# A change to a kernel

A Trainium2 kernel in raw Bass. Each change is traced through the code before it is run; then its result is given, and at the end why.

## The inputs

From the reference program:

~~~python
kernel_name = 'mk_sandwich_d1_jaxref_r4_1c79d3'
~~~

The reference program's inputs, by name, type and shape:

~~~text
L0_attn_hidden_states: float32 [4, 1024, 256]
L0_attn_Wq: float32 [256, 256]
L0_attn_Wk: float32 [256, 256]
L0_attn_fc1_w: float32 [16, 1]
L0_attn_fc1_b: float32 [16]
L0_attn_fc2_w: float32 [256, 16]
L0_attn_fc2_b: float32 [256]
L0_ffn_gate_w: float32 [256, 8]
L0_ffn_gate_b: float32 [8]
L0_ffn_w1: float32 [8, 256, 1024]
L0_ffn_b1: float32 [8, 1024]
L0_ffn_w2: float32 [8, 1024, 256]
L0_ffn_b2: float32 [8, 256]
~~~

## The kernel

This version passes the check below. Parts that the changes do not touch are left out, as marked.

~~~python
from contextlib import ExitStack
import numpy as np
import concourse.bass as bass
from concourse import mybir
F32 = mybir.dt.float32
F32R = mybir.dt.float32r
BF16 = mybir.dt.bfloat16
I32 = mybir.dt.int32
U32 = mybir.dt.uint32
ALU = mybir.AluOpType
ACT = mybir.ActivationFunctionType
AX_X = mybir.AxisListType.X
P = 128
EPS = 1e-5
RSQRT_MAGIC = float(0x5F3759DF)
MASKED = -1e30
B, L, D = 4, 1024, 256
NT = B * L
KC = D // P
TB = L // P
TT = NT // P
INNER = 16
HK = INNER + 1
HID = 64
NE, F = 8, 1024
FC = F // P
TM = 256
TPE = NT // TM
MAXG = 2 * NT // TM + NE
SG = 4
STEPS = TT // SG
PAIRS = STEPS // 2
REGION = NT + TM
XW = D + 4
ONE = 1
C_END, C_TILES, C_ROW = 0, NE, 2 * NE
TAB = MAXG + 2 * TPE + 1
C_ALL = C_ROW + TAB
BATCH_SENT = 2 * TB * 16
SENT_FIRST = TB
RSQRT_LINKS = 10
LN1_LINKS = 1 + RSQRT_LINKS
ROPE_LINKS = 3
HID_LINKS = 3
MID_LINKS = RSQRT_LINKS + 1 + 1 + RSQRT_LINKS
FIRST = 6
ROUTE_LINKS = 11
def hold(eng, sem, value, passed):
    eng.wait_ge(sem, value)
    eng.sem_inc(passed, 1)
class Chain:
    def __init__(self, eng, sem, done, links, passed=None):
        self.eng, self.sem, self.done, self.links, self.n, self.passed = eng, sem, done, links, 0, passed
# ... lines 54 to 59 left out
    def end(self):
        assert self.n == self.links, (self.n, self.links)
def rsqrt(ch, out, var, work):
    dve = ch.eng
    v, y, t = work
    ch(dve.tensor_scalar(v, var, EPS, None, ALU.add))
    ch(dve.tensor_scalar(y.bitcast(I32), v.bitcast(I32), -0.5, RSQRT_MAGIC, ALU.mult, ALU.add))
    ch(dve.tensor_tensor(t, y, y, ALU.mult))
    ch(dve.tensor_tensor(t, t, v, ALU.mult))
    ch(dve.tensor_scalar(out, t, 0.375, -1.25, ALU.mult, ALU.add))
    ch(dve.tensor_tensor(t, t, out, ALU.mult))
    ch(dve.scalar_tensor_tensor(out=y, in0=t, scalar=1.875, in1=y, op0=ALU.add, op1=ALU.mult))
    ch(dve.tensor_tensor(t, y, y, ALU.mult))
    ch(dve.scalar_tensor_tensor(out=t, in0=t, scalar=-0.5, in1=v, op0=ALU.mult, op1=ALU.mult))
    ch(dve.scalar_tensor_tensor(out=out, in0=t, scalar=1.5, in1=y, op0=ALU.add, op1=ALU.mult))
def build(nc, x_in, wqT, wkT, fc1_w, fc1_b, fc2_wT, fc2_b, low_rows, gate_w, gate_b, w1, b1T, w2, b2,
# ... lines 76 to 78 left out
    sorted_x = nc.dram_tensor("sorted_x", [NE * REGION, XW], F32).ap()
    sum_y = nc.dram_tensor("sum_y", [NT + TM, D], F32).ap()
    with ExitStack() as ctx:
        def sb(name, shape, dt, c=ctx):
            return c.enter_context(nc.sbuf_tensor(name, shape, dt))
        def sem(name, c=ctx):
            return c.enter_context(nc.semaphore(name))
        x_all = sb("x_all", [P, TT, D], F32)
        attn_shift = sb("attn_shift", [P, TT], F32)
        ident = sb("ident", [P, P], F32)
        b2_all = sb("b2_all", [P, NE, D], F32)
        b1_all = sb("b1_all", [P, NE, FC], F32)
# ... lines 91 to 99 left out
        xt = sb("xt", [P, TM // P, XW], F32)
# ... lines 101 to 105 left out
        passed = sem("passed")
# ... lines 107 to 120 left out
        def split_on_act(act, e, par, loads):
            if type(e) is not int or e > 0:
                act.wait_ge(b1_taken, e)
            act.wait_ge(weights_in[par], loads * 32)
            act.activation(w_hi[par][:, 0, :], w_stage[par][:, 0, :], ACT.Copy).then_inc(w_hi_ready[0], 1)
            act.activation(b1_now[par][:], b1_all[:, bass.ds(e, 1), :].rearrange("p e c -> p (e c)"),
                           ACT.Copy).then_inc(b1_taken, 1)
        def split_on_dve(dve, e, par, loads):
            dve.wait_ge(weights_in[par], loads * 32)
            dve.tensor_copy(w_hi[par][:, 1, :], w_stage[par][:, 1, :]).then_inc(w_hi_ready[1], 1)
            low_part(dve, e, par, 0)
        with ExitStack() as actx:
            def sa(name, shape, dt):
                return sb(name, shape, dt, actx)
            def pa(name, shape, dt):
                return actx.enter_context(nc.psum_tensor(name, shape, dt))
            def sm(name):
                return sem(name, actx)
# ... lines 139 to 146 left out
            fc1w = sa("fc1w", [P, INNER], F32)
            fc1b = sa("fc1b", [P, INNER], F32)
            fc2 = sa("fc2", [P, D], F32)
            fc2_hi = sa("fc2_hi", [P, D], F32R)
            fc2_parts = sa("fc2_parts", [P, D], F32R)
            lowrow = sa("lowrow", [P, 1], F32)
            gatew = sa("gatew", [P, KC, NE], F32)
            gateb = sa("gateb", [NE, 1], F32)
# ... lines 155 to 157 left out
            fill = sa("fill", [P, TM // P, XW], F32)
            fill_i = sa("fill_i", [P, TM // P], I32)
            stats = sa("stats", [P, TB, 6], F32)
            mv = sa("mv", [P, TB, 2], F32)
            rstd = sa("rstd", [P, TB], F32)
            shift = sa("shift", [P, TB], F32)
            nwork = sa("nwork", [P, 3, TB], F32)
            xn = sa("xn", [P, TB, D], F32)
            xT_hi = sa("xT_hi", [P, KC, L], F32R)
            xT_lo = sa("xT_lo", [P, KC, L], F32R)
# ... lines 168 to 171 left out
            probs = sa("probs", [P, L], BF16)
            osum = sa("osum", [P, TB], F32)
            hid16 = sa("hid16", [P, TB, INNER], F32)
            hid = sa("hid", [P, TB, HID], F32)
            hidT = sa("hidT", [P, TB // 2, P], F32R)
            mstats = sa("mstats", [P, TB, 6], F32)
            mmv = sa("mmv", [P, TB, 2], F32)
            mrstd = sa("mrstd", [P, 2, TB], F32)
            mshift = sa("mshift", [P, TB], F32)
            mwork = sa("mwork", [P, 3, TB], F32)
            x3T = sa("x3T", [P, KC, L], F32)
            wqk = x3T[:].rearrange("p k n -> p (k n)")[:, 0:KC * 2 * D].rearrange("p (k i d) -> p k i d", k=KC, i=2)
# ... lines 184 to 209 left out
            pWord = pP[0:1, 0, 0:P]
            pRank = pP[:, 1, 0:TB * NE]
            pTot = pP[:, 1, TB * NE:2 * TB * NE]
            x_first = [sm("x_first0"), sm("x_first1")]
            x_second = sm("x_second")
            x_rest = sm("x_rest")
            ident_in = sm("ident_in")
# ... lines 217 to 234 left out
            summed = sm("summed")
            mid_link = sm("mid_link")
            hid_link = sm("hid_link")
            attn_measured = sm("attn_measured")
            attn_aggregated = sm("attn_aggregated")
            hid_ready = sm("hid_ready")
            hid_turned = sm("hid_turned")
            hidT_ready = sm("hidT_ready")
# ... lines 243 to 267 left out
            CONSTS = 6 + 12
            with nc.Block() as block:
# ... lines 270 to 338 left out
                def _(act):
                    act.sem_inc(gexp_ready, ONE)
                    def norm_x(b):
                        act.wait_ge(xn_stats, b + 1)
                        act.wait_ge(xn_turned, b * 4)
                        for t in range(TB):
                            act.activation(xn[:, t, :], x_all[:, b * TB + t, :], ACT.Identity, bias=shift[:, t:t + 1],
                                           scale=rstd[:, t:t + 1]).then_inc(xn_ready, 1)
                    def turn_hi(b):
                        act.wait_ge(projected, b * 8)
                        for n in range(2 * KC):
# ... lines 350 to 360 left out
                    def sum_exps(b, tiles):
                        act.wait_ge(hid_ready, b + ONE)
                        for t in tiles:
                            act.wait_ge(scored, b * TB + t + 1)
                            act.wait_ge(summed, b * TB + t)
                            n = (t + 1) * P
                            act.activation(probs[:, 0:n],
                                           pS[:, 2 * (t % 2):2 * (t % 2) + 2, :].rearrange("p b n -> p (b n)")[:, 0:n],
                                           ACT.Exp, scale=1.0 / D ** 0.5,
                                           accum_out=osum[:, t:t + 1]).then_inc(summed, 1)
                    def take_hid(c):
                        act.wait_ge(hid_turned, c + 1 + ONE)
                        act.activation(hidT[:].rearrange("p g n -> p (g n)"), pT[:, 0, :],
                                       ACT.Copy).then_inc(hidT_ready, 1)
                    def norm_x3(c):
                        act.wait_ge(x3_stats, c + 1)
                        act.wait_ge(rows_left, c + ONE)
                        for h in range(2):
                            for t in range(4 * h, 4 * h + 4):
                                act.activation(xrow[:, t, 0:D], x_all[:, c * TB + t, :], ACT.Identity,
                                               bias=mshift[:, t:t + 1],
                                               scale=mrstd[:, 1, t:t + 1]).then_inc(x3_ready, 1)
                            for k in range(KC):
                                act.wait_ge(x3_turned, c * 4 + KC * h + k + 1)
                                act.activation(x3T[:, k, h * 512:(h + 1) * 512], pT[:, k, :],
# ... lines 386 to 396 left out
                    take_qk(0, 0)
                    act.wait_ge(consts_in, 16 * CONSTS)
                    split_on_act(act, 0, 0, 1)
                    sum_exps(0, range(TB))
                    with act.Fori(0, B - 1) as j:
                        take_hid(j)
                        norm_x(j + 1)
# ... lines 404 to 414 left out
                def _(pe):
# ... lines 416 to 426 left out
                            mm.then_inc(xn_turned, 1)
                    def project(b, routed):
                        pe.wait_ge(ranks_read, routed + ONE)
                        for n in range(8):
                            h, i, m = n // 4, (n // 2) % 2, n % 2
                            pe.wait_ge(xT_ready, b * 4 + 2 * (h + 1))
                            if n >= 2:
                                pe.wait_ge(qk_ready, b * 8 + n - 1)
                            tok = slice(h * 512, (h + 1) * 512)
                            mo = slice(m * P, (m + 1) * P)
                            for k in range(KC):
                                for w, x in ((wqk_lo, xT_hi), (wqk_hi, xT_hi), (wqk_hi, xT_lo)):
                                    mm = pe.matmul(pP[:, n % 2, :], w[:, k, i, mo], x[:, k, tok],
                                                   start=(k == 0 and w is wqk_lo), stop=(k == KC - 1 and x is xT_lo))
                            mm.then_inc(projected, 1)
                    def score(b, tiles):
                        pe.wait_ge(attn_added, b * TB)
                        for t in tiles:
                            if t == tiles[0]:
                                pe.wait_ge(roped, 2 * b + (1 if tiles[-1] < TB // 2 else 2))
                            if t >= 2:
                                pe.wait_ge(summed, b * TB + t - 1)
                            keys = (t + 1) * P
                            for a in range(0, keys, 512):
                                n = min(512, keys - a)
                                bank = pS[:, 2 * (t % 2) + a // 512, :]
                                last = a + n == keys
                                for m in range(KC):
                                    mm = pe.matmul(bank[:, 0:n], qkr[:, 0, m, t * P:(t + 1) * P],
                                                   qkr[:, 1, m, a:a + n], start=(m == 0), stop=(m == KC - 1 and not last))
                                if last:
                                    mm = pe.matmul(bank[:, n - P:n], identb[:], mask[:], start=False, stop=True)
                            mm.then_inc(scored, 1)
                    def attention_mlp(c):
                        pe.wait_ge(hid_ready, c + 1 + ONE)
                        for g in range(TB // 2):
                            mm = pe.transpose(pT[:, 0, g * P:(g + 1) * P],
                                              hid[:, 2 * g:2 * g + 2, :].rearrange("p t h -> p (t h)"), ident[:])
                        mm.then_inc(hid_turned, 1)
                        pe.wait_ge(hidT_ready, c + 1)
                        pe.wait_ge(summed, (c + 1) * TB)
                        for g in range(TB // 2):
                            for j in range(2):
                                rows = slice(HID * j, HID * j + 3 * HK)
                                mm = pe.matmul(pA[:, 4 * j + g, :], hidT[rows, g, :], fc2_parts[rows, :],
                                               start=True, stop=True)
                            if g % 2 == 1:
                                mm.then_inc(mlp_done, 1)
                    def gate(c, fronts):
                        for h in range(2):
                            for k in range(KC):
# ... lines 478 to 506 left out
                    project(0, 0)
                    pe.wait_ge(tables_in, 64)
                    pe.wait_ge(pool_set, 8)
                    pe.wait_ge(set_up, 8)
                    score(0, range(TB // 2))
                    score(0, range(TB // 2, TB))
                    with pe.Fori(0, B - 1) as j:
                        attention_mlp(j)
                        turn_x(j + 1)
                        project(j + 1, j)
# ... lines 517 to 526 left out
                def _(dve):
                    dve.sem_inc(hid_ready, ONE)
                    dve.sem_inc(ranks_read, ONE)
                    def measure_x(b, tiles=range(TB)):
                        for t in tiles:
                            s = dve.bn_stats(stats[:, t, :], x_all[:, b * TB + t, :])
                        if tiles[-1] == TB - 1:
                            s.then_inc(x_measured, 1)
                    def scale_x(b):
                        hold(dve, x_measured, b + 1, passed)
                        ch = Chain(dve, ln1_link, b, LN1_LINKS, passed)
                        for t in range(TB):
                            s = dve.bn_aggr(mv[:, t, :], stats[:, t, :])
                        ch(s)
                        dve.wait_ge(xn_ready, b * TB)
                        rsqrt(ch, rstd[:], mv[:, :, 1], [nwork[:, i, :] for i in range(3)])
                        dve.scalar_tensor_tensor(out=shift[:], in0=mv[:, :, 0], scalar=-1.0, in1=rstd[:],
                                                 op0=ALU.mult, op1=ALU.mult).then_inc(xn_stats, 1)
                        ch.end()
                    def turn_lo(b, pieces=range(2 * KC)):
                        for n in pieces:
                            h, k = n // KC, n % KC
                            dve.wait_ge(xT_hi_ready, b * 4 + n + 1)
                            tok = slice(h * 512, (h + 1) * 512)
                            dve.tensor_tensor(xT_lo[:, k, tok], pT[:, n % 2, :], xT_hi[:, k, tok].bitcast(F32),
                                              ALU.subtract).then_inc(xT_ready, 1)
                    def rope(call, b, taken, n0, n1):
                        dve.wait_ge(qk_ready, taken)
                        dve.wait_ge(scored, b * TB)
                        n = n1 - n0
                        co = cos_sb[:, n0:n1].rearrange("p (o n) -> p o n", o=1).to_broadcast([P, 2, n])
                        si = sin_sb[:, n0:n1].rearrange("p (o n) -> p o n", o=1).to_broadcast([P, 2, n])
                        ch = Chain(dve, rope_link, call, ROPE_LINKS)
                        for m, op in ((0, ALU.subtract), (1, ALU.add)):
                            dve.tensor_tensor(rope_a[:, :, 0:n], qk[:, :, m, n0:n1], co, ALU.mult)
                            ch(dve.tensor_tensor(rope_b[:, :, 0:n], qk[:, :, 1 - m, n0:n1], si, ALU.mult))
                            last = dve.tensor_tensor(qkr[:, :, m, n0:n1], rope_a[:, :, 0:n], rope_b[:, :, 0:n], op)
                            if m == 0:
                                ch(last)
                        ch.end()
                        last.then_inc(roped, 2 * n // L)
                    def hidden(c):
                        dve.wait_ge(summed, (c + 1) * TB)
                        dve.wait_ge(hid_turned, c + ONE)
                        ch = Chain(dve, hid_link, c, HID_LINKS)
                        ch(dve.tensor_tensor(hid16[:], osum[:].rearrange("p (t o) -> p t o", o=1).to_broadcast([P, TB, INNER]),
                                             fc1w[:].rearrange("p (o i) -> p o i", o=1).to_broadcast([P, TB, INNER]),
                                             ALU.mult))
                        ch(dve.tensor_tensor(hid16[:], hid16[:],
                                             fc1b[:].rearrange("p (o i) -> p o i", o=1).to_broadcast([P, TB, INNER]),
                                             ALU.add))
                        hi, lo, hi2 = (hid[:, :, HK * i:HK * i + INNER].bitcast(F32R) for i in range(3))
                        dve.tensor_scalar(hi2, hid16[:], 0.0, None, ALU.max)
                        ch(dve.tensor_scalar(hi, hid16[:], 0.0, None, ALU.max))
                        dve.scalar_tensor_tensor(out=lo, in0=hid16[:], scalar=0.0, in1=hi.bitcast(F32),
                                                 op0=ALU.max, op1=ALU.subtract).then_inc(hid_ready, 1)
                        ch.end()
                    def stats_attn(c):
                        for g in range(TB // 2):
                            if g % 2 == 0:
                                dve.wait_ge(mlp_done, c * (TB // 4) + g // 2 + 1)
                            for j in range(2):
                                s = dve.bn_stats(mstats[:, 2 * g + j, :], pA[:, 4 * j + g, :])
                        s.then_inc(attn_measured, 1)
                    def aggregate():
                        for t in range(TB):
                            s = dve.bn_aggr(mmv[:, t, :], mstats[:, t, :])
                        return s
                    def aggregate_attn(c):
                        hold(dve, attn_measured, c + 1, passed)
                        aggregate().then_inc(attn_aggregated, 1)
                    def mid(c):
                        work = [mwork[:, i, :] for i in range(3)]
                        ch = Chain(dve, mid_link, c, MID_LINKS, passed)
                        dve.wait_ge(attn_aggregated, c + 1)
                        rsqrt(ch, mrstd[:, 0, :], mmv[:, :, 1], work)
                        dve.scalar_tensor_tensor(out=attn_shift[:, bass.ds(c * TB, TB)], in0=mmv[:, :, 0], scalar=-1.0,
                                                 in1=mrstd[:, 0, :], op0=ALU.mult, op1=ALU.mult)
                        for t in range(TB):
                            xt = x_all[:, c * TB + t, :]
                            s = dve.scalar_tensor_tensor(out=xt, in0=pA[:, 4 * (t % 2) + t // 2, :],
                                                         scalar=mrstd[:, 0, t:t + 1], in1=xt,
                                                         op0=ALU.mult, op1=ALU.add).then_inc(attn_added, 1)
                        hold(dve, attn_added, (c + 1) * TB, passed)
                        for t in range(TB):
                            s = dve.bn_stats(mstats[:, t, :], x_all[:, c * TB + t, :])
                        ch(s, own=True)
                        ch(aggregate())
                        rsqrt(ch, mrstd[:, 1, :], mmv[:, :, 1], work)
                        dve.wait_ge(x3_ready, c * TB)
                        dve.scalar_tensor_tensor(out=mshift[:], in0=mmv[:, :, 0], scalar=-1.0, in1=mrstd[:, 1, :],
                                                 op0=ALU.mult, op1=ALU.mult).then_inc(x3_stats, 1)
                        ch.end()
                    def route(c):
                        ch = Chain(dve, route_link, c, ROUTE_LINKS, passed)
# ... lines 622 to 659 left out
                        dve.tensor_tensor(xrow[:, :, D + 3], gexp[:], xrow[:, :, D + 2],
                                          ALU.mult).then_inc(rows_ready, 1)
                        ch.end()
                    def steer_table():
                        n = [0]
                        def ch(ins):
                            n[0] += 1
                            ins.then_inc(steer_link, 1)
                            dve.wait_ge(steer_link, n[0])
                        end, count, tiles, incl, base, keep = (cnt[:, i, 0:NE] for i in range(6))
                        ch(dve.tensor_copy(end, carry[:, :, TB]))
                        dve.tensor_copy(steer[:, C_END:C_END + NE], end[0:1, :]).then_inc(ends_ready, 1)
                        done = gm[:, 4, :]
                        dve.tensor_scalar(done, carry[:, :, 0], -float(TM), None, ALU.add)
                        dve.memset(keep, 1.0)
                        ch(dve.scalar_tensor_tensor(out=count, in0=iota_e[:], scalar=-float(REGION), in1=end,
                                                    op0=ALU.mult, op1=ALU.add))
                        ch(dve.tensor_scalar(cnt_i[:, 0, :], count, float(TM - 1), None, ALU.add))
                        ch(dve.tensor_scalar(cnt_i[:, 1, :], cnt_i[:, 0, :], int(np.log2(TM)), None,
                                             ALU.arith_shift_right))
                        ch(dve.tensor_copy(tiles, cnt_i[:, 1, :]))
                        ch(dve.tensor_tensor_scan(incl, keep, tiles, 0.0, ALU.mult, ALU.add))
                        ch(dve.tensor_tensor(base, incl, tiles, ALU.subtract))
                        dve.scalar_tensor_tensor(out=steer[:, C_TILES:C_TILES + NE], in0=base[0:1, :], scalar=32.0,
                                                 in1=tiles[0:1, :], op0=ALU.mult, op1=ALU.add)
                        g = ids[:, 0:1]
                        mine, row, late, tmp = (gm[:, i, :] for i in range(4))
                        dve.tensor_scalar(mine, base, g, None, ALU.is_le)
                        ch(dve.tensor_scalar(tmp, base, g, None, ALU.subtract))
                        dve.scalar_tensor_tensor(out=mine, in0=incl, scalar=g, in1=mine, op0=ALU.is_gt, op1=ALU.mult)
                        ch(dve.tensor_scalar(tmp, tmp, -float(TM), None, ALU.mult))
                        ch(dve.scalar_tensor_tensor(out=row, in0=iota_e[:], scalar=float(REGION), in1=tmp,
                                                    op0=ALU.mult, op1=ALU.add))
                        ch(dve.tensor_tensor(late, row, done, ALU.is_gt))
                        ch(dve.scalar_tensor_tensor(out=row, in0=row, scalar=2.0, in1=late, op0=ALU.mult, op1=ALU.add))
                        ch(dve.tensor_tensor(row, row, mine, ALU.mult))
                        ch(dve.tensor_reduce(gcol[:, 0:2], gm[:, 0:2, :], AX_X, ALU.add))
                        dve.tensor_scalar(gcol[:, 2:3], gcol[:, 0:1], -1.0, 1.0, ALU.mult, ALU.add)
                        ch(dve.tensor_scalar(gcol[:, 3:4], end[:, 0:1], 2.0, 1.0, ALU.mult, ALU.add))
                        dve.scalar_tensor_tensor(out=gword[:], in0=gcol[:, 2:3], scalar=gcol[:, 3:4],
                                                 in1=gcol[:, 1:2], op0=ALU.mult, op1=ALU.add).then_inc(words_ready, 1)
                        dve.wait_ge(words_turned, 1)
                        dve.tensor_copy(steer[:, C_ROW:C_ROW + TAB], pWord[:, 0:TAB]).then_inc(steer_ready, 1)
# ... lines 703 to 712 left out
                    for i in range(0, 3, 2):
                        at = HK * i + INNER
                        dve.tensor_scalar(hid[:, :, at], hid[:, :, HID - 1], 1.0, None, ALU.add)
                    dve.tensor_copy(ids[:], ids_i[:])
                    dve.memset(scan_keep[:], 1.0)
                    dve.tensor_copy(iota_e[:], iota_i[:]).then_inc(set_up, 1)
                    dve.wait_ge(set_up, 3)
# ... lines 720 to 726 left out
                    dve.wait_ge(tables_in, 64)
                    rope(0, 0, 4, 0, L // 2)
                    dve.wait_ge(consts_in, 16 * CONSTS)
                    for j in range(2):
                        rows = slice(HID * j, HID * j + 3 * HK)
                        dve.tensor_copy(fc2_hi[rows, :], fc2[rows, :]).then_inc(set_up, 1)
                    dve.wait_ge(set_up, 6)
                    for j in range(2):
                        rows = slice(HID * j, HID * j + 3 * HK)
                        dve.scalar_tensor_tensor(out=fc2_parts[rows, :], in0=fc2_hi[rows, :].bitcast(F32),
                                                 scalar=lowrow[rows, 0:1], in1=fc2[rows, :],
                                                 op0=ALU.mult, op1=ALU.add).then_inc(set_up, 1)
                    rope(1, 0, 8, L // 2, L)
                    split_on_dve(dve, 0, 0, 1)
                    dve.wait_ge(x_rest, 16 * (B - 2))
                    def batch(j, more):
                        hidden(j)
                        if more:
                            measure_x(j + 2)
                        stats_attn(j)
                        turn_lo(j + 1, range(0, 2))
                        aggregate_attn(j)
                        turn_lo(j + 1, range(2, 4))
                        mid(j)
                        rope(j + 2, j + 1, (j + 2) * 8, 0, L)
                        if more:
                            scale_x(j + 2)
                        route(j)
                    with dve.Fori(0, B - 2) as j:
                        batch(j, True)
                    batch(B - 2, False)
                    hidden(B - 1)
                    stats_attn(B - 1)
                    aggregate_attn(B - 1)
                    mid(B - 1)
                    route(B - 1)
                    steer_table()
        y_sum = [sb(f"y_sum{s}", [P, SG, D], F32) for s in range(2)]
# ... lines 765 to 768 left out
        with ExitStack() as ectx:
            def se(name, shape, dt):
                return sb(name, shape, dt, ectx)
            def pe_sum(name, shape, dt):
                return ectx.enter_context(nc.psum_tensor(name, shape, dt))
            def sm(name):
                return sem(name, ectx)
# ... lines 776 to 807 left out
            TAG_LINKS = 4
# ... lines 809 to 881 left out
                    def turn_hi(g):
                        act.wait_ge(tile_turned, g + 1)
                        act.activation(xeT_hi[:], pX[:], ACT.Copy).then_inc(xeT_hi_ready, 1)
# ... lines 885 to 942 left out
                    def turn_lo(g):
                        dve.wait_ge(xeT_hi_ready, g + 1)
                        dve.tensor_tensor(xeT_lo[:], pX[:], xeT_hi[:].bitcast(F32), ALU.subtract).then_inc(xeT_ready, 1)
                        dve.wait_ge(tile_in, 16 * (g + 1))
                        dve.tensor_copy(tag[:], xt[:, :, D:XW]).then_inc(tag_saved, 1)
# ... lines 948 to 982 left out
        with ExitStack() as octx:
            def so(name, shape, dt):
                return sb(name, shape, dt, octx)
            def sm(name):
                return sem(name, octx)
# ... lines 988 to 998 left out
            last_normed = sm("last_normed")
            last_ready = sm("last_ready")
            stored = sm("stored")
            OUT_LINKS = 3 + RSQRT_LINKS
            out_tiles = out_rows.rearrange("(t p) d -> p t d", p=P)
            def residual(eng, s, normed, count, done):
                eng.wait_ge(normed, count)
                eng.tensor_tensor(z[s][:], z[s][:], x_all[:, s * SG:(s + 1) * SG, :], ALU.add).then_inc(done, 1)
            with nc.Block() as block:
# ... lines 1008 to 1019 left out
                def _(dve):
                    for v in range(PAIRS):
# ... lines 1022 to 1029 left out
                            last = dve.bn_aggr(fmv[:, t, :], fstats[:, t, :])
                        ch(last)
                        rsqrt(ch, frstd[:, two], fmv[:, :, 1], [fwork[:, i, :] for i in range(3)])
                        ch(dve.scalar_tensor_tensor(out=fshift[:, two], in0=fmv[:, :, 0], scalar=-1.0,
                                                    in1=frstd[:, two], op0=ALU.mult, op1=ALU.mult))
                        ch.end()
                        dve.tensor_tensor(fshift[:, two], fshift[:, two], attn_shift[:, two], ALU.add).then_inc(out_stats, 1)
                    s = STEPS - 1
                    dve.wait_ge(out_stats, PAIRS)
                    for t in range(SG):
# ... lines 1040 to 1055 left out
                def _(pool):
                    for s in range(STEPS - 1):
                        residual(pool, s, out_normed, s + 1, out_ready)
def low_rows():
    at = np.arange(P) % HID // HK
# ... lines 1061 to 1064 left out
    row, col = np.arange(P)[:, None], np.arange(P)[None, :]
# ... lines 1066 to 1072 left out
def kernel(**inputs):
# ... lines 1074 to 1095 left out
    args = [nc.dram_tensor(k, v.shape, mybir.dt.from_np(v.dtype), kind="ExternalInput").ap() for k, v in arrays.items()]
    args.append(nc.dram_tensor("out", [B, L, D], F32, kind="ExternalOutput").ap())
# ... lines 1098 to 1101 left out
~~~

## The check

Each version is built for the chip and then run in the instruction-level simulator with its race detector on. The run must end, and the outputs must be finite and agree with the reference within bounds. A version can fail by a data race, a semaphore race, a deadlock, NaN or inf, wrong values, a read of memory that it has not written, or a refusal by the build. The simulator fills memory that was never written with NaN and refuses most reads of bytes that still belong to an earlier tile. The race detector takes semaphore waits and drains, with what follows from them, as order. Queue order serves between TensorE's matmuls and transposes, except in the row-tile case below; on another engine it does not order a compute instruction's write after an earlier compute instruction's read, whatever the distance. It also counts as data races, when nothing orders them, two engines on one PSUM bank and 32-partition quadrant, reads included; two matmuls from different row tiles of one tiling mode into one bank and quadrant; and two Pool instructions in which different Q7 cores both read or both write the same 16 partitions, the cores being counted from each operand's start partition. A wait on an engine's compute instruction covers its earlier compute instructions. Most reads of SBUF or PSUM bytes last written under another tensor's name are refused, padding included.

## Change 1, to the kernel above

~~~diff
--- before.py
+++ after.py
@@ -21,6 +21,7 @@
 TT = NT // P
 INNER = 16
 HK = INNER + 1
+HQ = INNER + 2
 HID = 64
 NE, F = 8, 1024
 FC = F // P
@@ -42,7 +43,7 @@
 LN1_LINKS = 1 + RSQRT_LINKS
 ROPE_LINKS = 3
 HID_LINKS = 3
-MID_LINKS = RSQRT_LINKS + 1 + 1 + RSQRT_LINKS
+MID_LINKS = 2 + RSQRT_LINKS + 1 + 1 + RSQRT_LINKS
 FIRST = 6
 ROUTE_LINKS = 11
 def hold(eng, sem, value, passed):
@@ -62,7 +63,7 @@
 def rsqrt(ch, out, var, work):
     dve = ch.eng
     v, y, t = work
-    ch(dve.tensor_scalar(v, var, EPS, None, ALU.add))
+    ch(dve.tensor_scalar(v, var, 0.0, EPS, ALU.max, ALU.add))
     ch(dve.tensor_scalar(y.bitcast(I32), v.bitcast(I32), -0.5, RSQRT_MAGIC, ALU.mult, ALU.add))
     ch(dve.tensor_tensor(t, y, y, ALU.mult))
     ch(dve.tensor_tensor(t, t, v, ALU.mult))
@@ -84,7 +85,6 @@
         def sem(name, c=ctx):
             return c.enter_context(nc.semaphore(name))
         x_all = sb("x_all", [P, TT, D], F32)
-        attn_shift = sb("attn_shift", [P, TT], F32)
         ident = sb("ident", [P, P], F32)
         b2_all = sb("b2_all", [P, NE, D], F32)
         b1_all = sb("b1_all", [P, NE, FC], F32)
@@ -147,7 +147,14 @@
             fc1w = sa("fc1w", [P, INNER], F32)
             fc1b = sa("fc1b", [P, INNER], F32)
             fc2 = sa("fc2", [P, D], F32)
+            fc2_stats = sa("fc2_stats", [P, 6], F32)
+            fc2_mv = sa("fc2_mv", [P, 2], F32)
+            fc2c = sa("fc2c", [P, D], F32)
             fc2_hi = sa("fc2_hi", [P, D], F32R)
+            fc2T = sa("fc2T", [P, KC, 3 * HK], F32)
+            gram = sa("gram", [P, HQ], F32)
+            gram_hi = sa("gram_hi", [P, HQ], F32R)
+            gram_parts = sa("gram_parts", [P, HQ], F32R)
             fc2_parts = sa("fc2_parts", [P, D], F32R)
             lowrow = sa("lowrow", [P, 1], F32)
             gatew = sa("gatew", [P, KC, NE], F32)
@@ -158,10 +165,10 @@
             fill = sa("fill", [P, TM // P, XW], F32)
             fill_i = sa("fill_i", [P, TM // P], I32)
             stats = sa("stats", [P, TB, 6], F32)
-            mv = sa("mv", [P, TB, 2], F32)
-            rstd = sa("rstd", [P, TB], F32)
-            shift = sa("shift", [P, TB], F32)
-            nwork = sa("nwork", [P, 3, TB], F32)
+            mv = sa("mv", [P, 2 * TB, 2], F32)
+            rstd = sa("rstd", [P, 2 * TB], F32)
+            shift = sa("shift", [P, 2 * TB], F32)
+            nwork = sa("nwork", [P, 3, 2 * TB], F32)
             xn = sa("xn", [P, TB, D], F32)
             xT_hi = sa("xT_hi", [P, KC, L], F32R)
             xT_lo = sa("xT_lo", [P, KC, L], F32R)
@@ -172,12 +179,13 @@
             probs = sa("probs", [P, L], BF16)
             osum = sa("osum", [P, TB], F32)
             hid16 = sa("hid16", [P, TB, INNER], F32)
+            hid1 = sa("hid1", [P, TB, HK], F32)
             hid = sa("hid", [P, TB, HID], F32)
             hidT = sa("hidT", [P, TB // 2, P], F32R)
             mstats = sa("mstats", [P, TB, 6], F32)
-            mmv = sa("mmv", [P, TB, 2], F32)
-            mrstd = sa("mrstd", [P, 2, TB], F32)
-            mshift = sa("mshift", [P, TB], F32)
+            quad = sa("quad", [P, TB, HK], F32)
+            attn_var = sa("attn_var", [P, TB], F32)
+            attn_rstd = sa("attn_rstd", [P, TB], F32)
             mwork = sa("mwork", [P, 3, TB], F32)
             x3T = sa("x3T", [P, KC, L], F32)
             wqk = x3T[:].rearrange("p k n -> p (k n)")[:, 0:KC * 2 * D].rearrange("p (k i d) -> p k i d", k=KC, i=2)
@@ -210,6 +218,9 @@
             pWord = pP[0:1, 0, 0:P]
             pRank = pP[:, 1, 0:TB * NE]
             pTot = pP[:, 1, TB * NE:2 * TB * NE]
+            pQuad = pP[:, :, 256:256 + TB // 2 * HQ]
+            pFc2T = pT[:, 0, 0:KC * 3 * HK]
+            pGram = pT[:, 1, 0:HQ]
             x_first = [sm("x_first0"), sm("x_first1")]
             x_second = sm("x_second")
             x_rest = sm("x_rest")
@@ -235,8 +246,14 @@
             summed = sm("summed")
             mid_link = sm("mid_link")
             hid_link = sm("hid_link")
-            attn_measured = sm("attn_measured")
-            attn_aggregated = sm("attn_aggregated")
+            fc2_link = sm("fc2_link")
+            fc2_ready = sm("fc2_ready")
+            fc2_turned = sm("fc2_turned")
+            fc2T_ready = sm("fc2T_ready")
+            gram_done = sm("gram_done")
+            gram_ready = sm("gram_ready")
+            quad_done = sm("quad_done")
+            quad_read = sm("quad_read")
             hid_ready = sm("hid_ready")
             hid_turned = sm("hid_turned")
             hidT_ready = sm("hidT_ready")
@@ -342,8 +359,9 @@
                         act.wait_ge(xn_stats, b + 1)
                         act.wait_ge(xn_turned, b * 4)
                         for t in range(TB):
-                            act.activation(xn[:, t, :], x_all[:, b * TB + t, :], ACT.Identity, bias=shift[:, t:t + 1],
-                                           scale=rstd[:, t:t + 1]).then_inc(xn_ready, 1)
+                            act.activation(xn[:, t, :], x_all[:, b * TB + t, :], ACT.Identity,
+                                           bias=shift[:, TB + t:TB + t + 1],
+                                           scale=rstd[:, TB + t:TB + t + 1]).then_inc(xn_ready, 1)
                     def turn_hi(b):
                         act.wait_ge(projected, b * 8)
                         for n in range(2 * KC):
@@ -378,8 +396,8 @@
                         for h in range(2):
                             for t in range(4 * h, 4 * h + 4):
                                 act.activation(xrow[:, t, 0:D], x_all[:, c * TB + t, :], ACT.Identity,
-                                               bias=mshift[:, t:t + 1],
-                                               scale=mrstd[:, 1, t:t + 1]).then_inc(x3_ready, 1)
+                                               bias=shift[:, t:t + 1],
+                                               scale=rstd[:, t:t + 1]).then_inc(x3_ready, 1)
                             for k in range(KC):
                                 act.wait_ge(x3_turned, c * 4 + KC * h + k + 1)
                                 act.activation(x3T[:, k, h * 512:(h + 1) * 512], pT[:, k, :],
@@ -397,7 +415,10 @@
                     take_qk(0, 0)
                     act.wait_ge(consts_in, 16 * CONSTS)
                     split_on_act(act, 0, 0, 1)
-                    sum_exps(0, range(TB))
+                    sum_exps(0, range(TB // 2))
+                    act.wait_ge(fc2_turned, 1)
+                    act.activation(fc2T[:].rearrange("p k r -> p (k r)"), pFc2T, ACT.Copy).then_inc(fc2T_ready, 1)
+                    sum_exps(0, range(TB // 2, TB))
                     with act.Fori(0, B - 1) as j:
                         take_hid(j)
                         norm_x(j + 1)
@@ -427,6 +448,7 @@
                             mm.then_inc(xn_turned, 1)
                     def project(b, routed):
                         pe.wait_ge(ranks_read, routed + ONE)
+                        pe.wait_ge(quad_read, routed + ONE + (0 if type(b) is int and b == 0 else 1))
                         for n in range(8):
                             h, i, m = n // 4, (n // 2) % 2, n % 2
                             pe.wait_ge(xT_ready, b * 4 + 2 * (h + 1))
@@ -459,19 +481,40 @@
                             mm.then_inc(scored, 1)
                     def attention_mlp(c):
                         pe.wait_ge(hid_ready, c + 1 + ONE)
+                        if type(c) is not int:
+                            pe.wait_ge(gram_ready, 2 * 4)
                         for g in range(TB // 2):
                             mm = pe.transpose(pT[:, 0, g * P:(g + 1) * P],
                                               hid[:, 2 * g:2 * g + 2, :].rearrange("p t h -> p (t h)"), ident[:])
                         mm.then_inc(hid_turned, 1)
                         pe.wait_ge(hidT_ready, c + 1)
+                        for g in range(TB // 2):
+                            for j in range(2):
+                                rows = slice(HID * j, HID * j + 3 * HK)
+                                at = g * HQ
+                                mm = pe.matmul(pQuad[:, j, at:at + HQ], hidT[rows, g, :], gram_parts[rows, :],
+                                               start=True, stop=True)
+                        mm.then_inc(quad_done, 1)
                         pe.wait_ge(summed, (c + 1) * TB)
                         for g in range(TB // 2):
                             for j in range(2):
                                 rows = slice(HID * j, HID * j + 3 * HK)
                                 mm = pe.matmul(pA[:, 4 * j + g, :], hidT[rows, g, :], fc2_parts[rows, :],
                                                start=True, stop=True)
-                            if g % 2 == 1:
-                                mm.then_inc(mlp_done, 1)
+                        mm.then_inc(mlp_done, 1)
+                    def turn_fc2():
+                        pe.wait_ge(fc2_ready, 2)
+                        for k in range(KC):
+                            mm = pe.transpose(pFc2T[:, k * 3 * HK:(k + 1) * 3 * HK], fc2c[0:3 * HK, k * P:(k + 1) * P],
+                                              ident[0:3 * HK, 0:3 * HK])
+                        mm.then_inc(fc2_turned, 1)
+                    def square_fc2():
+                        pe.wait_ge(fc2T_ready, 1)
+                        for j in range(2):
+                            for k in range(KC):
+                                mm = pe.matmul(pGram[HID * j:HID * j + 3 * HK, :], fc2T[:, k, :], fc2T[:, k, 0:HQ],
+                                               start=(k == 0), stop=(k == KC - 1))
+                        mm.then_inc(gram_done, 1)
                     def gate(c, fronts):
                         for h in range(2):
                             for k in range(KC):
@@ -507,9 +550,11 @@
                     project(0, 0)
                     pe.wait_ge(tables_in, 64)
                     pe.wait_ge(pool_set, 8)
-                    pe.wait_ge(set_up, 8)
+                    pe.wait_ge(set_up, 4)
                     score(0, range(TB // 2))
+                    turn_fc2()
                     score(0, range(TB // 2, TB))
+                    square_fc2()
                     with pe.Fori(0, B - 1) as j:
                         attention_mlp(j)
                         turn_x(j + 1)
@@ -527,20 +572,24 @@
                 def _(dve):
                     dve.sem_inc(hid_ready, ONE)
                     dve.sem_inc(ranks_read, ONE)
+                    dve.sem_inc(quad_read, ONE)
                     def measure_x(b, tiles=range(TB)):
                         for t in tiles:
                             s = dve.bn_stats(stats[:, t, :], x_all[:, b * TB + t, :])
                         if tiles[-1] == TB - 1:
                             s.then_inc(x_measured, 1)
+                    def aggregate_x():
+                        for t in range(TB):
+                            s = dve.bn_aggr(mv[:, TB + t, :], stats[:, t, :])
+                        return s
                     def scale_x(b):
                         hold(dve, x_measured, b + 1, passed)
                         ch = Chain(dve, ln1_link, b, LN1_LINKS, passed)
-                        for t in range(TB):
-                            s = dve.bn_aggr(mv[:, t, :], stats[:, t, :])
-                        ch(s)
+                        ch(aggregate_x())
                         dve.wait_ge(xn_ready, b * TB)
-                        rsqrt(ch, rstd[:], mv[:, :, 1], [nwork[:, i, :] for i in range(3)])
-                        dve.scalar_tensor_tensor(out=shift[:], in0=mv[:, :, 0], scalar=-1.0, in1=rstd[:],
+                        at = slice(TB, 2 * TB)
+                        rsqrt(ch, rstd[:, at], mv[:, at, 1], [nwork[:, i, at] for i in range(3)])
+                        dve.scalar_tensor_tensor(out=shift[:, at], in0=mv[:, at, 0], scalar=-1.0, in1=rstd[:, at],
                                                  op0=ALU.mult, op1=ALU.mult).then_inc(xn_stats, 1)
                         ch.end()
                     def turn_lo(b, pieces=range(2 * KC)):
@@ -578,44 +627,46 @@
                         hi, lo, hi2 = (hid[:, :, HK * i:HK * i + INNER].bitcast(F32R) for i in range(3))
                         dve.tensor_scalar(hi2, hid16[:], 0.0, None, ALU.max)
                         ch(dve.tensor_scalar(hi, hid16[:], 0.0, None, ALU.max))
+                        dve.tensor_scalar(hid1[:, :, 0:INNER], hid16[:], 0.0, None, ALU.max)
                         dve.scalar_tensor_tensor(out=lo, in0=hid16[:], scalar=0.0, in1=hi.bitcast(F32),
                                                  op0=ALU.max, op1=ALU.subtract).then_inc(hid_ready, 1)
                         ch.end()
-                    def stats_attn(c):
-                        for g in range(TB // 2):
-                            if g % 2 == 0:
-                                dve.wait_ge(mlp_done, c * (TB // 4) + g // 2 + 1)
-                            for j in range(2):
-                                s = dve.bn_stats(mstats[:, 2 * g + j, :], pA[:, 4 * j + g, :])
-                        s.then_inc(attn_measured, 1)
-                    def aggregate():
-                        for t in range(TB):
-                            s = dve.bn_aggr(mmv[:, t, :], mstats[:, t, :])
-                        return s
-                    def aggregate_attn(c):
-                        hold(dve, attn_measured, c + 1, passed)
-                        aggregate().then_inc(attn_aggregated, 1)
-                    def mid(c):
-                        work = [mwork[:, i, :] for i in range(3)]
+                    def mid(c, more):
                         ch = Chain(dve, mid_link, c, MID_LINKS, passed)
-                        dve.wait_ge(attn_aggregated, c + 1)
-                        rsqrt(ch, mrstd[:, 0, :], mmv[:, :, 1], work)
-                        dve.scalar_tensor_tensor(out=attn_shift[:, bass.ds(c * TB, TB)], in0=mmv[:, :, 0], scalar=-1.0,
-                                                 in1=mrstd[:, 0, :], op0=ALU.mult, op1=ALU.mult)
+                        dve.wait_ge(hid_ready, c + 1 + ONE)
+                        hold(dve, quad_done, c + 1, passed)
+                        ch(dve.tensor_tensor(quad[:].rearrange("p (g j) k -> p g j k", j=2),
+                                             pQuad.rearrange("p j (g k) -> p g j k", k=HQ)[:, :, :, 0:HK],
+                                             hid1[:].rearrange("p (g j) k -> p g j k", j=2), ALU.mult))
+                        dve.sem_inc(quad_read, 1)
+                        ch(dve.tensor_reduce(attn_var[:], quad[:], AX_X, ALU.add))
+                        rsqrt(ch, attn_rstd[:], attn_var[:], [mwork[:, i, :] for i in range(3)])
+                        hold(dve, mlp_done, c + 1, passed)
                         for t in range(TB):
                             xt = x_all[:, c * TB + t, :]
                             s = dve.scalar_tensor_tensor(out=xt, in0=pA[:, 4 * (t % 2) + t // 2, :],
-                                                         scalar=mrstd[:, 0, t:t + 1], in1=xt,
+                                                         scalar=attn_rstd[:, t:t + 1], in1=xt,
                                                          op0=ALU.mult, op1=ALU.add).then_inc(attn_added, 1)
                         hold(dve, attn_added, (c + 1) * TB, passed)
                         for t in range(TB):
                             s = dve.bn_stats(mstats[:, t, :], x_all[:, c * TB + t, :])
                         ch(s, own=True)
-                        ch(aggregate())
-                        rsqrt(ch, mrstd[:, 1, :], mmv[:, :, 1], work)
+                        for t in range(TB):
+                            s = dve.bn_aggr(mv[:, t, :], mstats[:, t, :])
+                        if more:
+                            hold(dve, x_measured, c + 3, passed)
+                            s = aggregate_x()
+                        ch(s)
                         dve.wait_ge(x3_ready, c * TB)
-                        dve.scalar_tensor_tensor(out=mshift[:], in0=mmv[:, :, 0], scalar=-1.0, in1=mrstd[:, 1, :],
-                                                 op0=ALU.mult, op1=ALU.mult).then_inc(x3_stats, 1)
+                        if more:
+                            dve.wait_ge(xn_ready, (c + 2) * TB)
+                        n = 2 * TB if more else TB
+                        rsqrt(ch, rstd[:, 0:n], mv[:, 0:n, 1], [nwork[:, i, 0:n] for i in range(3)])
+                        dve.scalar_tensor_tensor(out=shift[:, 0:TB], in0=mv[:, 0:TB, 0], scalar=-1.0,
+                                                 in1=rstd[:, 0:TB], op0=ALU.mult, op1=ALU.mult).then_inc(x3_stats, 1)
+                        if more:
+                            dve.scalar_tensor_tensor(out=shift[:, TB:n], in0=mv[:, TB:n, 0], scalar=-1.0,
+                                                     in1=rstd[:, TB:n], op0=ALU.mult, op1=ALU.mult).then_inc(xn_stats, 1)
                         ch.end()
                     def route(c):
                         ch = Chain(dve, route_link, c, ROUTE_LINKS, passed)
@@ -660,6 +711,30 @@
                         dve.tensor_tensor(xrow[:, :, D + 3], gexp[:], xrow[:, :, D + 2],
                                           ALU.mult).then_inc(rows_ready, 1)
                         ch.end()
+                    def center_fc2():
+                        for j in range(2):
+                            rows = slice(HID * j, HID * j + 3 * HK)
+                            dve.bn_stats(fc2_stats[rows, :], fc2[rows, :]).then_inc(fc2_link, 1)
+                            dve.wait_ge(fc2_link, 2 * j + 1)
+                            dve.bn_aggr(fc2_mv[rows, :], fc2_stats[rows, :]).then_inc(fc2_link, 1)
+                            dve.wait_ge(fc2_link, 2 * j + 2)
+                            dve.tensor_scalar(fc2c[rows, :], fc2[rows, :], fc2_mv[rows, 0:1], None,
+                                              ALU.subtract).then_inc(fc2_ready, 1)
+                    def halve_fc2():
+                        dve.wait_ge(gram_done, 1)
+                        for j in range(2):
+                            rows = slice(HID * j, HID * j + 3 * HK)
+                            dve.tensor_scalar(gram[rows, :], pGram[rows, :], 1.0 / D, None, ALU.mult).then_inc(gram_ready, 1)
+                            dve.tensor_copy(fc2_hi[rows, :], fc2c[rows, :]).then_inc(fc2_link, 1)
+                            dve.wait_ge(gram_ready, 4 * j + 1)
+                            dve.tensor_copy(gram_hi[rows, :], gram[rows, :]).then_inc(gram_ready, 1)
+                            dve.wait_ge(gram_ready, 4 * j + 2)
+                            dve.wait_ge(fc2_link, 4 + j + 1)
+                            for hi, full, parts in ((gram_hi, gram, gram_parts), (fc2_hi, fc2c, fc2_parts)):
+                                dve.scalar_tensor_tensor(out=parts[rows, :], in0=hi[rows, :].bitcast(F32),
+                                                         scalar=lowrow[rows, 0:1], in1=full[rows, :],
+                                                         op0=ALU.mult, op1=ALU.add).then_inc(gram_ready, 1)
+                            dve.wait_ge(gram_ready, 4 * j + 4)
                     def steer_table():
                         n = [0]
                         def ch(ins):
@@ -713,6 +788,7 @@
                     for i in range(0, 3, 2):
                         at = HK * i + INNER
                         dve.tensor_scalar(hid[:, :, at], hid[:, :, HID - 1], 1.0, None, ALU.add)
+                    dve.memset(hid1[:, :, INNER:HK], 1.0)
                     dve.tensor_copy(ids[:], ids_i[:])
                     dve.memset(scan_keep[:], 1.0)
                     dve.tensor_copy(iota_e[:], iota_i[:]).then_inc(set_up, 1)
@@ -727,38 +803,24 @@
                     dve.wait_ge(tables_in, 64)
                     rope(0, 0, 4, 0, L // 2)
                     dve.wait_ge(consts_in, 16 * CONSTS)
-                    for j in range(2):
-                        rows = slice(HID * j, HID * j + 3 * HK)
-                        dve.tensor_copy(fc2_hi[rows, :], fc2[rows, :]).then_inc(set_up, 1)
-                    dve.wait_ge(set_up, 6)
-                    for j in range(2):
-                        rows = slice(HID * j, HID * j + 3 * HK)
-                        dve.scalar_tensor_tensor(out=fc2_parts[rows, :], in0=fc2_hi[rows, :].bitcast(F32),
-                                                 scalar=lowrow[rows, 0:1], in1=fc2[rows, :],
-                                                 op0=ALU.mult, op1=ALU.add).then_inc(set_up, 1)
+                    center_fc2()
                     rope(1, 0, 8, L // 2, L)
                     split_on_dve(dve, 0, 0, 1)
+                    halve_fc2()
                     dve.wait_ge(x_rest, 16 * (B - 2))
                     def batch(j, more):
                         hidden(j)
                         if more:
                             measure_x(j + 2)
-                        stats_attn(j)
-                        turn_lo(j + 1, range(0, 2))
-                        aggregate_attn(j)
-                        turn_lo(j + 1, range(2, 4))
-                        mid(j)
+                        turn_lo(j + 1)
+                        mid(j, more)
                         rope(j + 2, j + 1, (j + 2) * 8, 0, L)
-                        if more:
-                            scale_x(j + 2)
                         route(j)
                     with dve.Fori(0, B - 2) as j:
                         batch(j, True)
                     batch(B - 2, False)
                     hidden(B - 1)
-                    stats_attn(B - 1)
-                    aggregate_attn(B - 1)
-                    mid(B - 1)
+                    mid(B - 1, False)
                     route(B - 1)
                     steer_table()
         y_sum = [sb(f"y_sum{s}", [P, SG, D], F32) for s in range(2)]
@@ -999,7 +1061,7 @@
             last_normed = sm("last_normed")
             last_ready = sm("last_ready")
             stored = sm("stored")
-            OUT_LINKS = 3 + RSQRT_LINKS
+            OUT_LINKS = 2 + RSQRT_LINKS
             out_tiles = out_rows.rearrange("(t p) d -> p t d", p=P)
             def residual(eng, s, normed, count, done):
                 eng.wait_ge(normed, count)
@@ -1030,10 +1092,9 @@
                             last = dve.bn_aggr(fmv[:, t, :], fstats[:, t, :])
                         ch(last)
                         rsqrt(ch, frstd[:, two], fmv[:, :, 1], [fwork[:, i, :] for i in range(3)])
-                        ch(dve.scalar_tensor_tensor(out=fshift[:, two], in0=fmv[:, :, 0], scalar=-1.0,
-                                                    in1=frstd[:, two], op0=ALU.mult, op1=ALU.mult))
+                        dve.scalar_tensor_tensor(out=fshift[:, two], in0=fmv[:, :, 0], scalar=-1.0,
+                                                 in1=frstd[:, two], op0=ALU.mult, op1=ALU.mult).then_inc(out_stats, 1)
                         ch.end()
-                        dve.tensor_tensor(fshift[:, two], fshift[:, two], attn_shift[:, two], ALU.add).then_inc(out_stats, 1)
                     s = STEPS - 1
                     dve.wait_ge(out_stats, PAIRS)
                     for t in range(SG):
~~~

### Trace

1. Hunks in order.
- `HQ = 18`; `MID_LINKS` gains 2; `rsqrt` opens with max(var, 0) + EPS.
- `attn_shift` goes. New SBUF: `fc2_stats`, `fc2_mv`, `fc2c`, `fc2T`, `gram`, `gram_hi`, `gram_parts`, `hid1`, `quad`, `attn_var`, `attn_rstd`. `mv`, `rstd`, `shift`, `nwork` double to 16 columns; `mmv`, `mrstd`, `mshift` go.
- PSUM views: `pQuad` in both `pP` banks, columns 256:328; `pFc2T` in `pT` bank 0; `pGram` in `pT` bank 1.
- Semaphores: eight added, two removed.
- ACT: norm_x uses columns 8:16, norm_x3 0:8; an `fc2T` copy splits `sum_exps(0)`.
- PE: `quad_read` wait in `project`; Gram wait and quad matmuls in `attention_mlp`; one `mlp_done` per batch; `turn_fc2`, `square_fc2`; `set_up` wait 8 to 4.
- DVE: `aggregate_x`, new `mid`, `center_fc2`, `halve_fc2`, `hid1` memset and relu; attention statistics removed; LN1 of batch j+2 joins `mid`.
- Output: the shift addition goes; `OUT_LINKS` drops by one.

2. Is the algebra equivalent? Subtracting each `fc2` row's mean makes every MLP output row zero-mean, bias row 16 included. The variance is then h^T G h with G = Fc Fc^T / D, h of 17 values. `gram` has `3 * HK` = 51 rows, matching the hi, lo, hi2 sections of `hid`; its 18th column duplicates row 0 and is dropped by `0:HK`. `hid1` holds relu in 0:16 and 1.0 in column 16. The old output stage added `attn_shift` because the uncentred value entered `x_all`; a centred value needs none. The max guards a slightly negative rounded variance. This closes on the centring line.

3. Are layouts aligned? `hidT[rows, g, :]` with j is tile 2g+j. `pQuad` j selects the bank, g*18 the column. The view `p j (g k) -> p g j k` matches `hid1` split `(g j)`. The last tile, g=3, j=1, lies at columns 310:328, inside the bank. The multiply has one PSUM and one SBUF input and at most three free dimensions. Reading two banks in one instruction is stated by the Trainium skill's advanced details page.

4. Do row tiles collide? j=0 uses partitions 0:51 and bank 0; j=1 uses 64:115 and bank 1. `pA` index 4*j+g puts j=0 in its first two banks and j=1 in the next two. `square_fc2` contracts 128 partitions in both cases; only the output's column tile changes, partitions 0 and 64, covering quadrants 0-1 and 2-3. Each has its own start at k=0, clearing only its quadrants according to the Trainium skill's PSUM page. No collision.

5. Is `pP` free when `pQuad` is written? Among the earlier users are ACT's qk reads and DVE's rank reads. `attention_mlp(0)` waits `hid_ready` 2, which follows `rope(1, 0, 8, ...)`, hence `qk_ready` 8. `attention_mlp(j+1)` waits on `hidden(j+1)`, after rope of batch j+1 and `route(j)` in DVE's order; a wait on that instruction covers the earlier reads. In reverse, `project(j+1, j)` waits `quad_read` j+2: initial 1 plus mids 0..j. `dve.sem_inc(quad_read, 1)` follows the chained multiply. Chain's `__call__` is left out, but rsqrt's dependent steps rest on it waiting. At j=0 the wait is 2, at j=2 it is 4. `project(0, 0)` wants 1. Rank matmuls of c depend on routing, which follows `mid(c)`; `gate`, `rank` are partly unseen.

6. Could that wait deadlock? PE runs `attention_mlp(j)`, `turn_x(j+1)`, then `project(j+1)`. DVE runs `hidden(j)`, `turn_lo(j+1)`, `mid(j)`. `mid` needs `quad_done` j+1 and `mlp_done` j+1, both before `project`; `turn_lo` needs `turn_x`, also before it. ACT does `take_hid(j)` and `norm_x(j+1)`; the latter needs `xn_stats` j+2, supplied by the preamble for j=0 and `mid(j-1, True)` for j=1,2. No cycle.

7. Startup order. DVE: rope of half 0, `center_fc2`, rope of half 1, split, `halve_fc2`. PE: score tiles 0-3, `turn_fc2`, tiles 4-7, `square_fc2`. ACT: sums 0-3, copy, sums 4-7. Score tile 4 needs `summed` 3. `turn_fc2` needs `fc2_ready` 2, given before rope 1. ACT's copy needs `fc2_turned`, issued before tile 4. Tile 6 needs `summed` 5, after the copy. `halve_fc2` needs `gram_done`, after all scores. It terminates.

8. Is `pT` free then? `project(0)` waits `xT_ready` 4, so DVE finished reading all four pieces, and ACT before it through `xT_hi_ready`. ACT's `pFc2T` read precedes `fc2T_ready`, which `square_fc2` awaits before later transposes. DVE's `pGram` reads precede `gram_ready` 8, awaited by looped `attention_mlp` since j is not an int. The final call follows on the same PE queue.

9. Counts. `fc2_link`: 1,2,3,4 in centring, then 5 and 6, matching `4 + j + 1`. `gram_ready` grows by four per j and waits 4j+1, 4j+2, 4j+4. `fc2c` rows written by DVE are ordered for halving through `fc2_ready`, PE and `gram_done`. `mid` links: 2 + 10 + 1 + 1 + 10 = 24, equal to `MID_LINKS`. The old `set_up` waits imply four increments before the two `fc2_hi` copies, so 4 is reached; the `fc2_parts` need is now met by `gram_ready`. `OUT_LINKS` loses the one removed link.

10. Shared statistics. `mid(c, True)` writes `rstd[:, 0:16]` after `x3_ready` c*8 and `xn_ready` (c+2)*8, so ACT has read both halves: for c=0, norm_x of batches 0 and 1; for c=1, batch 2 also. `x_measured` c+3 follows `measure_x(c+2)` plus two in the preamble. For c=2 and 3 only columns 0:8 are touched, leaving batch 3's values. `ch(s)` on the last aggregate covers the first eight. The unchained final shift operations read `mv` and `rstd`, overwritten only in the next `mid`, many waits later.

11. Other DVE hazards. `mid` waits `hid_ready` c+2, the lo operation that follows the relu into `hid1`. Its column 16 memset precedes the `set_up` increment that DVE waits on. `hidden(c+1)` rewrites `hid1` after the chained multiply. `hold(dve, mlp_done, c + 1, passed)` covers all eight `pA` matmuls, since matmuls complete in order; `score` waits `attn_added` before the following batch reuses scores.

12. Legality. `fc2T` is an F32 operand; the moving F32R ones in `attention_mlp` are 18 or 256 wide at even offsets. The fp32 transposes take 51 partitions with a 51x51 identity. SBUF growth is under 3 KiB and the total cannot be formed; unseen waits on `set_up` or `mlp_done` cannot be checked.

13. The riskiest new access is `pQuad` sharing `pP` with projections and ranks; `pe.wait_ge(quad_read, ...)` closes the read side and `hid_ready` the write side. No fault was found; a pass is forecast, with residual risk in numerical bounds and operand rules.

Verdict before the run: it passes the check (chance of passing: 83 in 100).

### Result

The version passed the check. It also gave the right result on a Trainium2 chip.

## Why change 1 passed

A near version failed with a data race:

~~~text
PsumBankConflict: PSUM bank conflict (core 0): PE WRITE(pP) and the earlier PE WRITE(pP) both use PSUM bank 3, partitions 0-31, and nothing orders them: the earlier instruction is PE instruction #107 and engine PE is only synchronized with PE instructions through #106. PSUM collision: two Tensor Engine matmuls from different row tiles (stationary operands at SBUF partitions 0 and 64, tiling mode 64x128) write the same PSUM bank quadrant (partitions 0-127 and 0-127) without ordering. The PE array runs different row tiles of one tiling mode concurrently; on trn2 this is NRT error 1004 (PSUM_COLLISION) at 4 or more fp32 columns per matmul and silently wrong sums at 1-2 columns.
[cut]
~~~

From that version to this one:

~~~diff
--- before.py
+++ after.py
@@ -219,5 +219,5 @@
             pRank = pP[:, 1, 0:TB * NE]
             pTot = pP[:, 1, TB * NE:2 * TB * NE]
-            pQuad = pP[:, 1, 256:256 + TB * HQ]
+            pQuad = pP[:, :, 256:256 + TB // 2 * HQ]
             pFc2T = pT[:, 0, 0:KC * 3 * HK]
             pGram = pT[:, 1, 0:HQ]
@@ -492,6 +492,6 @@
                             for j in range(2):
                                 rows = slice(HID * j, HID * j + 3 * HK)
-                                at = (2 * g + j) * HQ
-                                mm = pe.matmul(pQuad[:, at:at + HQ], hidT[rows, g, :], gram_parts[rows, :],
+                                at = g * HQ
+                                mm = pe.matmul(pQuad[:, j, at:at + HQ], hidT[rows, g, :], gram_parts[rows, :],
                                                start=True, stop=True)
                         mm.then_inc(quad_done, 1)
@@ -636,5 +636,7 @@
                         dve.wait_ge(hid_ready, c + 1 + ONE)
                         hold(dve, quad_done, c + 1, passed)
-                        ch(dve.tensor_tensor(quad[:], pQuad.rearrange("p (t k) -> p t k", k=HQ)[:, :, 0:HK], hid1[:], ALU.mult))
+                        ch(dve.tensor_tensor(quad[:].rearrange("p (g j) k -> p g j k", j=2),
+                                             pQuad.rearrange("p j (g k) -> p g j k", k=HQ)[:, :, :, 0:HK],
+                                             hid1[:].rearrange("p (g j) k -> p g j k", j=2), ALU.mult))
                         dve.sem_inc(quad_read, 1)
                         ch(dve.tensor_reduce(attn_var[:], quad[:], AX_X, ALU.add))
~~~

The easiest place to break was the variance matmul pair. For each `g`, `hidT[rows, g, :]` starts at partition 0 for `j = 0` and 64 for `j = 1`, which makes two row tiles. Both outputs cover the same 128 partitions and nothing orders the two, so they need different banks. `pQuad[:, j, at:at + HQ]` over `pP[:, :, 256:256 + TB // 2 * HQ]` gives `j = 0` the first bank of `pP` and `j = 1` the second. `pA[:, 4 * j + g, :]` separates `j` too.

The near version used `pP[:, 1, 256:256 + TB * HQ]` with `at = (2 * g + j) * HQ`: disjoint columns, but one bank. Its message reports two PE writes to `pP` in bank 3, from stationary operands at partitions 0 and 64, with nothing ordering #107. The pair is likely the `j = 0` and `j = 1` matmuls of one `g`. The message states the deciding rule: row tiles of one tiling mode run concurrently and may not write one bank quadrant unordered. The Trainium skill's PSUM page agrees. At 18 columns, both point to error 1004; the near version on a chip is not run.

The DVE multiply reads through `p j (g k) -> p g j k`, so tile `2 * g + j` still meets its own `hid1` row. `quad_read` keeps `project` off both banks until that read.

The trace in hindsight. The forecast was right. Step 4 decided it: it asked whether row tiles collide and closed on the split by `j`, which is the very line the near version lacked. Step 3 checked the matching read. 

Recounted: 24 `mid` links, `quad_read` waits of 2 and 4, last columns 310:328, net SBUF growth 2768 bytes per partition. Steps 5 and 11 rest on the left-out `__call__` of `Chain`, and step 12 left space and unseen waits open. The pass settles that the build fits and that the checker found no race or hang. The simulator and the chip run both gave right values, so the numerical doubt of step 13 closes for this test.

To carry over. When matmuls of one tiling mode with stationary operands at partitions 0 and 64 gain a new PSUM output and nothing orders them, check that each row tile writes its own bank or quadrant; disjoint columns of one bank and quadrant do not separate them.
